# A change to a kernel

A Trainium2 kernel in raw Bass. Each change is traced through the code before it is run; then its result is given, and at the end why.

## The inputs

From the reference program:

~~~python
kernel_name = 'mk_adaln_attn_ffn_d1_seqx_r4_f1e08c'
~~~

The reference program's inputs, by name, type and shape:

~~~text
x: float32 [32, 64, 1024]
itok_B_0_15: int32 [32]
itok_B_0_7: int32 [32]
itok_B_2182_4065: int32 [32]
_lenS: int32 [32]
L0_cond_weights: float32 [16, 64, 64]
L0_attn_scales_q: float32 [8, 4096]
L0_attn_scales_k: float32 [8, 1024]
L0_attn_scales_v: float32 [8, 1024]
L0_attn_scales_o: float32 [32, 1024]
L0_attn_qw_q: int32 [1024, 4096]
L0_attn_qw_k: int32 [1024, 1024]
L0_attn_qw_v: int32 [1024, 1024]
L0_attn_qw_o: int32 [4096, 1024]
L0_cond2_W_sess: float32 [8, 64, 128]
L0_cond2_b_sess: float32 [8, 128]
L0_cond2_W2: float32 [128, 64]
L0_cond2_b2: float32 [64]
L0_ffn_W_base: float32 [1024, 1024]
L0_ffn_b_base: float32 [1024]
L0_ffn_W_router: float32 [8, 1024]
L0_ffn_A: float32 [8, 16, 1024]
L0_ffn_B: float32 [8, 1024, 16]
~~~

## The kernel

This version passes the check below. Parts that the changes do not touch are left out, as marked.

~~~python
import math
from contextlib import ExitStack
import concourse.bass as bass
from concourse import mybir
B, SEQ, H = 32, 64, 1024
TOK = B * SEQ
HD, NH, NKV = 128, 32, 8
REP = NH // NKV
HID, NEXP, RANK = 128, 8, 16
P = 128
KT = H // P
CH = 512
NC = TOK // CH
CB = CH // SEQ
CT = CH // P
NT = TOK // P
UNITS = ("k", 0, 1, 2, 3)
NU = len(UNITS)
LANES = ((0, (0, 2, 4)), (4, (1, 3)))
ROUNDS = 3 * KT
# ... lines 21 to 28 left out
PIECES = 2
INT_PIECES = 2 * NU
INT_BATCHES = ((0, 4), (4, 7), (7, 10))
W_BITS = 11
H_BITS = 14
QKV_DOWN = 2.0 ** -26
# ... lines 35 to 37 left out
WB_STATS = KT
WB_PIECES = 2 * KT
A_PIECES = 2
def build(nc, x, cond_rep, ids_rep, seq_rep, len_rep, cond_w, s_q, s_q_cols, s_o_cols, s_k, s_v, s_o, q_q, q_k, q_v, q_o,
# ... lines 42 to 44 left out
    ALU, ACT, X = mybir.AluOpType, mybir.ActivationFunctionType, mybir.AxisListType.X
# ... lines 46 to 48 left out
    with ctx:
        def sb(name, shape, dt):
            return ctx.enter_context(nc.sbuf_tensor(name, shape, dt))
        def pb(name, shape=(P, CH), dt=f32):
# ... lines 53 to 56 left out
        hid = sb("hid", [P, 2, KT, TOK], f16)
        INT_END = NU * KT * P
        V_END = INT_END + 2 * KT * P
        STAGE_END = V_END + 2 * CH
        OUT_END = STAGE_END + REP * H
        CB_END = OUT_END + 2 * REP * CH
        wts = sb("wts", [P, CB_END + 4096], f16)
        w_int = wts[:, 0:INT_END].rearrange("p (u k n) -> p u k n", u=NU, k=KT)
# ... lines 65 to 67 left out
        int_first = wts[:, STAGE_END:CB_END].bitcast(i32).rearrange("p (s n) -> p s n", n=CH)
        int_even = sb("int_even", [P, CH], i32)
        int_stage = [int_even[:, :], wts[:, V_END:STAGE_END].bitcast(i32)]
        spare = wts[:, CB_END:].bitcast(f32)
        wo_stage = [spare[:, CH * n:CH * (n + 1)].bitcast(i32).rearrange("p (h n) -> p h n", h=REP) for n in range(2)]
        o_raw, o_safe, o_inv, o_ratio, o_last = (spare[:, 1888 + 32 * n:1920 + 32 * n] for n in range(5))
        x1_first = wts[:, 0:STAGE_END].bitcast(f32).rearrange("p (i n) -> p i n", i=CT)
        sc_raw = sb("sc_raw", [P, NU * KT], f32)
        sc_safe = sb("sc_safe", [P, NU * KT], f32)
        sc_inv = sb("sc_inv", [P, NU * KT], f32)
        ratio = sb("ratio", [P, NU * KT], f32)
# ... lines 79 to 83 left out
        sm = work[:, 4608:5632].rearrange("p (h b s) -> p h b s", h=2, b=CB)
        wb_stage = [work[:, 2048:3072], work[:, 4608:5632]]
        qb = sb("qb", [P, 2, 2, CB, 2, SEQ], f16)
        kb = sb("kb", [P, 2, CH], f16)
        vb = sb("vb", [P, 2, CT, HD], f16)
        pp = sb("pp", [P, 2, CH], f16)
        pt = sb("pt", [P, 2, CT, P], f16)
        cb = sb("cb", [P, 2, REP, CH], f16)
        cbs = [cb, cb_odd]
        rmax = sb("rmax", [P, 2, CB], f32)
        rsum = sb("rsum", [P, 2, CB], f32)
        rinv = sb("rinv", [P, 2, CB], f32)
# ... lines 96 to 101 left out
        stat = sb("stat", [P, 17 + WB_STATS], f32)
        top = sb("top", [P, 17], f32)
        wbmax = stat[:, 17:17 + WB_STATS]
# ... lines 105 to 109 left out
        raw = hid[:, :, :, :].bitcast(f32).rearrange("p l k t -> p (l k t)")
        wc = cb[:, :, :, :].bitcast(f32).rearrange("p a h c -> p (a h c)").rearrange("p (i d) -> p i d", i=NT)
        pj = [pb("pj0"), pb("pj1")]
        sa, sbk, ex = pb("sa"), pb("sbk"), pb("ex")
        tp = pb("tp", (P, 2, CT, P), f16)
        cx = [pb("cx0"), pb("cx1")]
        score_bank = [sbk, sa]
        unit_bank = [pj[0], pj[1], ex, pj[0], pj[1]]
        out_bank = [sbk, sa]
        shared = tp[:, :, :, :].bitcast(f32).rearrange("p l t n -> p (l t n)")
        names = """consts_in idx_in stats_in stats2_in wc_zero
                   stat_w stat_x stat_c2 stat_wb stat_x1 top_w top_x top_c2 top_wb top_x1
                   scal w_scales_ready h_scale_ready scales_ready
                   cond_done cond_hi cond_split
# ... lines 124 to 127 left out
                   tp_done pt_copied pv_done ctx_hi ctx_split wb_read
# ... lines 129 to 133 left out
        S = {n: sem(n) for n in names.split()}
# ... lines 135 to 137 left out
        u_done = [sem(f"u_done{u}") for u in range(NU)]
        u_scaled = [sem(f"u_scaled{u}") for u in range(NU)]
        rope_hi = [sem(f"rope_hi{u}") for u in range(NU)]
        qk_ready = [sem(f"qk_ready{u}") for u in range(NU)]
# ... lines 142 to 146 left out
        int_first_in = [sem(f"int_first_in{b}") for b in range(len(INT_BATCHES))]
        x_in = [sem(f"x_in{c}") for c in range(NC)]
        wc_in = [sem(f"wc_in{c}") for c in range(NC)]
        wb_in = [sem("wb_in0"), sem("wb_in1")]
# ... lines 151 to 176 left out
        def xpart(c, part):
            return hid[:, part, :, CH * c:CH * (c + 1)]
        def source_dst(i, kh, part):
            return hid[:, part, 4 * kh:4 * kh + 4, P * i:P * (i + 1)]
# ... lines 181 to 197 left out
        SH, S4, IS4, ISH, A, QS, KS, F_SCORE, AV, F_OUT, M = 0, 4, 8, 12, 16, 20, 24, 28, 32, 36, 40
# ... lines 199 to 203 left out
        def col(n, k=1):
            return sc[:, n:n + k]
        UNIT_SCALE = {u: col(S4 + {"k": 1, "v": 2}.get(u, 0)) for u in UNITS}
        UNIT_SCALE = [col(S4 + 1)] + [col(S4)] * (NU - 1)
# ... lines 208 to 214 left out
        base_bank = [cx[0], cx[1], sa, ex]
        gate_bank = [sbk, pj[0]]
        h_bank = [[cx[0], cx[1]], [pj[0], pj[1]]]
# ... lines 218 to 224 left out
        def y_tile(c, t):
            return y[:, CT * c:CT * (c + 1), :].rearrange("p i n -> p (i n)")[:, CH * t:CH * (t + 1)]
        def x1_tile(i):
            return x1_first[:, i, :] if i < CT else y[:, i - CT, :]
        def x1_part(k):
            return x1_tile(k // 2)[:, 512 * (k % 2):512 * (k % 2) + 512]
        def rope_write(u, part):
            if u == 0:
                return kb[:, part, :].rearrange("p (b s) -> p b s", b=CB)
            return qb[:, (u - 1) // 2, part, :, (u - 1) % 2, :]
        def rope_sum_of(u):
            return ra[:, u % 2, :].rearrange("p (b s) -> p b s", b=CB)
        turn_bank = [pj[0], pj[1], ex]
        def piece_dst(i, part):
            return w_v[:, part, 4 * i:4 * i + 4, :].rearrange("p k n -> p (k n)")
# ... lines 240 to 249 stand in the diff
            return cx[e][:, :].rearrange("p (h j s) -> p j h s", h=2, s=SEQ)[:, j]
        def ctx_dst(c, h, e, part):
            return cbs[c % 2][:, part, 2 * h:2 * h + 2, :].rearrange("p h (j e s) -> p e (h j) s", e=2, s=SEQ)[:, e]
        ACT_CHUNKS = 2
        def load_cond(queue, i, odd, c):
            s = queue.value_load(cidx[0:1, ds(i * 2 + odd, 1)], min_val=0, max_val=15)
            queue.dma_start(wc[SEQ * odd:SEQ * (odd + 1), ds(i, 1), SEQ * odd:SEQ * (odd + 1)],
                            cond_w[ds(s, 1), :, :].rearrange("a c d -> c a d")).then_inc(wc_in[c], 16)
        @block.sync
        def _(sp):
            at = [0]
            def load_stats(src, n, name, place=raw):
                sp.dma_start(place[:, at[0]:at[0] + n], src).then_inc(S[name], 16)
# ... lines 263 to 269 left out
            def load_x(c):
                sp.dma_start(y[:, CT * c:CT * (c + 1), :],
                             x[CH * c:CH * (c + 1), :].rearrange("(i p) n -> p i n", p=P)).then_inc(x_in[c], 16)
            load_x(0)
            def load_piece(g, i):
# ... lines 275 to 277 left out
                scale = s_v[4 * i:4 * i + 4, ds(g * HD, HD)].partition_broadcast(P)
                need(sp, S["dq_scaled"], g * PIECES + (i - 1))
                sp.dma_start(stage[:, i, 0, :].bitcast(i32).rearrange(shape, k=4), src).then_inc(staged[i], 16)
                sp.dma_start(stage[:, i, 1, :].rearrange(shape, k=4), scale).then_inc(staged[i], 16)
# ... lines 282 to 299 left out
            def load_first_ints(b):
                for p in range(*INT_BATCHES[b]):
                    dst = int_first[:, p, :] if p < 8 else int_stage[p % 2]
                    sp.dma_start(dst.rearrange("p (k n) -> p k n", k=4), int_source(0, p)).then_inc(int_first_in[b], 16)
            def load_scales(g):
                src = s_q_cols[ds(g * HD, HD), :]
                if not isinstance(g, int):
                    sp.wait_ge(S["sc_step"], g * 4)
                sp.dma_start(sc_raw[:, :], src).then_inc(S["sc_raw_in"], 16)
            sp.wait_ge(S["idx_in"], 16)
            sp.wait_ge(S["wc_zero"], 1)
            for c in range(NC):
                with sp.Fori(CT * c, CT * (c + 1)) as i:
                    load_cond(sp, i, 0, c)
                    if c >= ACT_CHUNKS:
                        load_cond(sp, i, 1, c)
                if c + 1 < NC:
# ... lines 317 to 326 stand in the diff
            load_wo(0, 0)
            load_wo(0, 1)
            sp.wait_ge(S["w_ready"], PIECES)
            for k in range(WB_STATS):
                if k >= 2:
                    sp.wait_ge(S["wb_read"], k - 1)
                sp.dma_start(wb_stage[k % 2], w_base_t[P * k:P * (k + 1), :]).then_inc(wb_in[k % 2], 16)
            for t in range(2, KT):
                load_wo(0, t)
            with sp.Fori(1, NKV) as g:
                for p in range(INT_PIECES):
                    load_int(g, p)
                    if p == 1:
                        load_scales(g)
                for i in range(PIECES):
# ... lines 342 to 357 left out
            sp.wait_ge(S["w_ready"], PIECES * NKV)
# ... lines 359 to 367 left out
            for u in range(NU):
                sp.wait_ge(u_done[u], KT * NC * NKV)
            for c in range(NC):
# ... lines 371 to 373 left out
                sp.dma_start(dst, x[CH * c:CH * (c + 1), :].rearrange("(i p) n -> p i n", p=P)).then_inc(x_again[c], 16)
            sp.wait_ge(S["probs_split"], 2 * NKV * NC)
            for z in range(WB_PIECES + A_PIECES):
# ... lines 377 to 379 left out
                if z < A_PIECES:
                    dst = dst.rearrange("p (k n) -> p k n", k=4)
                    src = a_t[CH * z:CH * (z + 1), :].rearrange("(k p) n -> p k n", p=P)
# ... lines 383 to 398 left out
        def _(gp):
            gp.memset(wc, 0.0).then_inc(S["wc_zero"], 1)
# ... lines 401 to 406 left out
            for c in range(NC):
                gp.wait_ge(S["cond_done"], KT * (c + 1))
# ... lines 409 to 421 left out
        def _(dve):
# ... lines 423 to 427 left out
            def dequant_scale(g, i):
                slot = i % 2
                dve.wait_ge(staged[slot], 32 * g + 32)
                need(dve, S["w_ready"], PIECES * g + (i - 1))
                dve.scalar_tensor_tensor(out=w32[:, slot, :], in0=stage[:, slot, 0, :].bitcast(i32), scalar=-8.0,
                                         in1=stage[:, slot, 1, :], op0=ALU.add, op1=ALU.mult).then_inc(S["dq_scaled"], 1)
            def dequant_split(g, i):
                dve.wait_ge(S["dq_hi"], PIECES * g + (i + 1))
                dve.scalar_tensor_tensor(out=piece_dst(i, 1), in0=w32[:, i % 2, :], scalar=col(S4 + 2),
                                         in1=piece_dst(i, 0), op0=ALU.mult, op1=ALU.subtract).then_inc(S["w_ready"], 1)
            def absmax(to, src, axis=X):
                return dve.tensor_reduce(to, src, axis, ALU.max, apply_absolute_value=True)
            def pow2(scale, inverse, of, n, b, bits_up):
                link(dve.tensor_scalar_max(of, of, TINY))
                link(dve.tensor_single_scalar(bits[:, b:b + n], of.bitcast(i32), EXPONENT, ALU.bitwise_and))
                link(dve.tensor_scalar(col(scale, n).bitcast(i32), bits[:, b:b + n], -1.0, float((254 + bits_up) << 23), ALU.mult, ALU.add))
# ... lines 444 to 446 left out
            for n, size in ((T_CW, 512), (T_S4, 256), (T_S4 + 1, 64), (T_S4 + 2, 64), (T_S4 + 3, 256)):
                last = absmax(stat[:, n:n + 1], raw[:, at:at + size])
                at += size
            last.then_inc(S["stat_w"], 1)
            def scales_inverted(g):
                dve.wait_ge(S["sc_raw_in"], 16 * g + 16)
                dve.tensor_single_scalar(sc_inv[:, :].bitcast(i32), sc_raw[:, :].bitcast(i32), 0x7FFFFFFF,
                                         ALU.bitwise_and).then_inc(S["sc_step"], 1)
                dve.wait_ge(S["sc_step"], 4 * g + 1)
                for n, lo, hi in ((1, 0, KT), (0, KT, NU * KT)):
                    dve.tensor_scalar(sc_safe[:, lo:hi], sc_inv[:, lo:hi], col(FLOOR + n), col(FLOOR2 + n), ALU.is_lt,
                                      ALU.mult).then_inc(S["sc_step"], 1)
                dve.wait_ge(S["sc_step"], 4 * g + 3)
                dve.tensor_tensor(sc_safe[:, :], sc_safe[:, :], sc_raw[:, :], ALU.add).then_inc(S["sc_step"], 1)
                dve.wait_ge(S["sc_step"], 4 * g + 4)
                dve.reciprocal(sc_inv[:, :], sc_safe[:, :]).then_inc(S["sc_inv"], 1)
            def unit_ratios(g, first, end):
                dve.wait_ge(S["sc_inv"], g + 1)
                need(dve, S["u_read"], NU * NC * g + (end - NU))
                to, safe, inv = (t[:, :].rearrange("p (u k) -> p u k", u=NU) for t in (ratio, sc_safe, sc_inv))
                dve.tensor_tensor(to[:, first:end, 0:KT - 1], safe[:, first:end, 0:KT - 1], inv[:, first:end, 1:KT], ALU.mult)
                for u in range(first, end):
                    last = dve.tensor_scalar(to[:, u, KT - 1:KT], safe[:, u, KT - 1:KT], UNIT_SCALE[u], None, ALU.mult)
                last.then_inc(S["sc_ready"], 1)
# ... lines 471 to 488 left out
            def chunk_max(c):
                dve.wait_ge(x_in[c], 16)
                absmax(stat[:, T_X + c:T_X + c + 1], y[:, CT * c:CT * (c + 1), :].rearrange("p i n -> p (i n)")).then_inc(S["stat_x"], 1)
            def chunk_scale(c):
                dve.wait_ge(S["top_x"], c + 1)
                m = col(BOUND + c)
                link(dve.scalar_tensor_tensor(out=m, in0=top[:, T_X + c:T_X + c + 1], scalar=float(SEQ),
                                              in1=top[:, T_CW:T_CW + 1], op0=ALU.mult, op1=ALU.mult))
                pow2(SH + c, ISH + c, m, 1, 4 + c, H_BITS).then_inc(S["h_scale_ready"], 1)
                dve.wait_ge(S["h_scale_ready"], c + 1)
            dve.wait_ge(S["top_w"], 1)
            link(dve.tensor_copy(col(M, 4), top[:, T_S4:T_S4 + 4]))
            dve.tensor_scalar(col(FLOOR, 4), col(M, 4), 2.0 ** -60, 2.0 ** -120, ALU.mult, ALU.max)
            link(dve.tensor_scalar(col(FLOOR2, 4), col(M, 4), 2.0 ** -59, 2.0 ** -119, ALU.mult, ALU.max))
            pow2(S4, IS4, col(M, 4), 4, 0, W_BITS).then_inc(S["w_scales_ready"], 1)
# ... lines 504 to 529 stand in the diff
                link(dve.tensor_scalar(col(KS, NC), col(A, NC), col(IS4 + 1), HD ** -0.5, ALU.mult, ALU.mult))
                link(dve.tensor_tensor(col(F_SCORE, NC), col(QS, NC), col(KS, NC), ALU.mult))
                link(dve.tensor_scalar(col(AV, NC), col(A, NC), col(IS4 + 2), None, ALU.mult))
            def small_stats():
                dve.wait_ge(S["c2_in"], 16 * 11)
                absmax(stat[:, T_B2:T_B2 + 1], b2_t)
                dve.wait_ge(S["stats2_in"], 80)
                at = 0
                for n, size in ((T_A, 1024), (T_R, 64), (T_W2, 64), (T_WS, 512), (T_BS, 8)):
                    last = absmax(stat[:, n:n + 1], spare[:, at:at + size])
                    at += size
                last.then_inc(S["stat_c2"], 1)
            def small_scales():
                dve.wait_ge(S["top_wb"], 1)
# ... lines 544 to 548 left out
            def small_operands():
                for n, (dst, src, scale) in enumerate(small_parts()):
                    dve.wait_ge(S["small_hi"], n + 1)
                    dve.scalar_tensor_tensor(out=dst(1), in0=src, scalar=scale, in1=dst(0), op0=ALU.mult,
                                             op1=ALU.subtract).then_inc(S["small_split"], 1)
# ... lines 554 to 563 left out
            def rope_cos(p4, u):
                src = unit_bank[u][:, :].rearrange("p (b s) -> p b s", b=CB)
                last = KT * u + KT - 1
                dve.wait_ge(u_done[u], upto(p4, KT, KT))
                for slot_user in range(u % 2, NU, 2):
                    need(dve, qk_ready[slot_user], upto(p4, 1, int(slot_user < u)))
                dve.scalar_tensor_tensor(out=rope_sum_of(u), in0=src, scalar=ratio[:, last:last + 1], in1=tables(cos_t, CB),
                                         op0=ALU.mult, op1=ALU.mult)
            def rope_sin(p4, u):
                half = HD // 2
                b = rb[:, :].rearrange("p (b s) -> p b s", b=CB)
                src = unit_bank[u][:, :].rearrange("p (b s) -> p b s", b=CB)
                last = KT * u + KT - 1
                need(dve, S["rope_sum"], upto(p4, NU, u))
                dve.scalar_tensor_tensor(out=b[0:half], in0=src[half:HD], scalar=ratio[half:HD, last:last + 1],
                                         in1=sin_t[half:HD, :].unsqueeze(1).broadcast_to([half, CB, SEQ]), op0=ALU.mult, op1=ALU.mult)
                dve.scalar_tensor_tensor(out=b[half:HD], in0=src[0:half], scalar=ratio[0:half, last:last + 1],
                                         in1=sin_t[0:half, :].unsqueeze(1).broadcast_to([half, CB, SEQ]), op0=ALU.mult,
                                         op1=ALU.mult).then_inc(S["u_read"], 1)
            def v_split(p4):
                dve.wait_ge(S["v_hi"], upto(p4, 1, 1))
                dve.scalar_tensor_tensor(out=vb[:, 1, :, :].rearrange("p t d -> p (t d)"), in0=shared, scalar=QKV_DOWN,
                                         in1=vb[:, 0, :, :].rearrange("p t d -> p (t d)"), op0=ALU.mult,
                                         op1=ALU.subtract).then_inc(S["v_read"], 1)
            def soft_mask(p4, h):
                dve.wait_ge(S["scores_done"], upto(p4, 2, h + 1))
                need(dve, S["probs_split"], upto(p4, 2, h - 1))
                dve.scalar_tensor_tensor(out=sm[:, h, :, :], in0=shared.rearrange("p (b s) -> p b s", b=CB),
                                         scalar=col(F_SCORE + p4[1]), in1=tables(mask_t, CB), op0=ALU.mult,
# ... lines 593 to 596 left out
            def soft_norm(p4, h):
# ... lines 598 to 603 left out
                dve.scalar_tensor_tensor(out=sm[:, h, :, :], in0=sm[:, h, :, :], scalar=P_UP,
                                         in1=rinv[:, h, :].unsqueeze(2).broadcast_to([P, CB, SEQ]), op0=ALU.mult,
                                         op1=ALU.mult).then_inc(S["probs"], 1)
            def rope_high(p4, u):
                dve.wait_ge(S["rope_sum"], upto(p4, NU, u + 1))
                need(dve, S["scores_done"], upto(p4, 2, 0))
                dve.tensor_copy(rope_write(u, 0), rope_sum_of(u)).then_inc(rope_hi[u], 1)
# ... lines 611 to 614 left out
            def rope_add(p4, u):
                dve.wait_ge(S["u_read"], upto(p4, NU, u + 1))
                dve.tensor_tensor(ra[:, u % 2, :], ra[:, u % 2, :], rb[:, :], ALU.add).then_inc(S["rope_sum"], 1)
            def rope_split(p4, u):
                dve.wait_ge(rope_hi[u], upto(p4, 1, 1))
                dve.tensor_tensor(rope_write(u, 1), rope_sum_of(u), rope_write(u, 0), ALU.subtract).then_inc(qk_ready[u], 1)
            def soft_shift(p4, h):
                dve.wait_ge(S["rowmaxed"], upto(p4, 2, h + 1))
                dve.tensor_tensor(sm[:, h, :, :], sm[:, h, :, :], rmax[:, h, :].unsqueeze(2).broadcast_to([P, CB, SEQ]),
                                  ALU.subtract).then_inc(shifted[h], 1)
            def prob_split(p4, h):
                dve.wait_ge(S["probs_hi"], upto(p4, 2, h + 1))
                dve.tensor_tensor(pp[:, 1, :], sm[:, h, :, :].rearrange("p b s -> p (b s)"), pp[:, 0, :],
                                  ALU.subtract).then_inc(S["probs_split"], 1)
# ... lines 629 to 633 left out
            def ctx_lo(p4, h):
                for e in range(2):
                    dve.wait_ge(S["ctx_hi"], upto(p4, 4, 2 * h + e + 1))
                    last = dve.scalar_tensor_tensor(out=ctx_dst(p4[1], h, e, 1), in0=ctx_src(e), scalar=1.0 / P_UP,
                                                    in1=ctx_dst(p4[1], h, e, 0), op0=ALU.mult, op1=ALU.subtract)
# ... lines 639 to 660 left out
            def int_piece(g, p):
                u, half = p // 2, p % 2
                dve.wait_ge(int_in[p % 2], 16 * NU * g + 16 * (p // 2 + 1 - NU))
# ... lines 664 to 674 left out
            def x1_max(k):
                dve.wait_ge(S["x1_added"], k + 1)
                return absmax(x1max[:, k:k + 1], x1_part(k))
            dve.wait_ge(S["consts_in"], 64)
            def step(p4, ahead, out4, between, pieces):
# ... lines 680 to 686 left out
                rope_high(p4, 4)
# ... lines 688 to 721 left out
                if ahead:
                    rope_high(ahead, 0)
# ... lines 724 to 728 left out
                if ahead:
# ... lines 730 to 732 left out
                    rope_high(ahead, 1)
# ... lines 734 to 748 left out
                if ahead:
                    rope_cos(ahead, 3)
                    rope_high(ahead, 2)
# ... lines 752 to 766 left out
            def group(g, first=False, last=False):
# ... lines 768 to 774 left out
                def next_scales(what, n):
                    if what == "rope" and n == 1:
                        scales_inverted(g + 1)
                    elif what == "rope" and n == 2:
                        unit_ratios(g + 1, 0, 3)
                def next_values(what, n):
                    if what == "rope" and n == NU - 1:
                        unit_ratios(g + 1, 3, NU)
                    elif what == "out" and n == 1:
                        dequant_scale(g + 1, 0)
                        dequant_scale(g + 1, 1)
                    elif what == "out" and n == 4:
                        dequant_split(g + 1, 0)
                        dequant_split(g + 1, 1)
                def int_pieces(i):
                    if i < NU - 1:
                        int_piece(g + 1, 2 * i)
                        int_piece(g + 1, 2 * i + 1)
                def last_int_pieces(i):
                    if i == NU - 1:
                        int_piece(g + 1, 2 * i)
                        int_piece(g + 1, 2 * i + 1)
                def wo_pieces(i):
                    if i < NU - 1:
# ... lines 799 to 804 left out
                        if n == 1:
                            small_stats()
                        if n:
                            x1_add(n - 1)
                            x1_max(n - 1)
                    elif what == "end":
                        x1_add(YT - 1)
                        x1_max(YT - 1)
                        small_scales()
                for c in range(NC):
                    if last:
                        between = (out_scales, nothing, nothing, finish)[c]
                    else:
                        between = (out_scales, nothing, next_scales, next_values)[c]
# ... lines 819 to 835 stand in the diff
            group(0, first=True)
            with dve.Fori(1, NKV - 1) as g:
                group(g)
            group(NKV - 1, last=True)
            end4 = (NKV - 1, NC - 1)
            for t in range(YT):
                x1_add(YT + 2 * t)
                x1_max(YT + 2 * t)
                x1_add(YT + 2 * t + 1)
                x1_max(YT + 2 * t + 1)
                add_out(end4, t)
            small_operands()
            mask_sessions()
            for k in range(3 * YT, NC * YT):
# ... lines 850 to 855 left out
            dve.tensor_copy(bias_t, ex[:, 0:B]).then_inc(S["bias_ready"], 1)
# ... lines 857 to 863 left out
            def h2_lo(i):
                for e in range(2):
                    for th in range(2):
                        dve.wait_ge(S["h2_hi"], 4 * i + 2 * e + th + 1)
                        t = slice(512 * th, 512 * th + 512)
                        dve.scalar_tensor_tensor(out=h2[i % 2][:, 1, e, t], in0=g32[:, e, t], scalar=col(SH2),
                                                 in1=h2[i % 2][:, 0, e, t], op0=ALU.mult, op1=ALU.subtract).then_inc(S["h2_split"], 1)
            def wf_lo(z):
                dve.wait_ge(S["wf_hi"], z + 1)
                dve.scalar_tensor_tensor(out=wf_dst(z, 1), in0=wstage[:, z % 2, :], scalar=wf_scale(z), in1=wf_dst(z, 0),
                                         op0=ALU.mult, op1=ALU.subtract).then_inc(S["wf_split"], 1)
# ... lines 875 to 883 left out
            def source_lo(i):
                for kh in range(2):
                    dve.wait_ge(S["xf_hi"], 2 * i + kh + 1)
                    dve.tensor_tensor(source_dst(i, kh, 1), src_tmp[i % 2][kh].rearrange("p (k t) -> p k t", k=4),
                                      source_dst(i, kh, 0), ALU.subtract).then_inc(S["xf_split"], 1)
# ... lines 889 to 923 left out
            step_of(dve.tensor_tensor(le, lg, l1.unsqueeze(2).broadcast_to([P, NT, NEXP]), ALU.subtract))
# ... lines 925 to 935 left out
            for c in range(NC):
                dve.wait_ge(S["wexp_done"], c + 1)
                dve.scalar_tensor_tensor(out=hw[:, CH * c:CH * (c + 1)], in0=hw[:, CH * c:CH * (c + 1)], scalar=col(F_LORA),
# ... lines 939 to 948 left out
        def _(act):
            def dequant_hi(g, i):
                act.wait_ge(S["dq_scaled"], PIECES * g + (i + 1))
                need(act, S["v_done"], NC * g)
                act.activation(piece_dst(i, 0), w32[:, i, :], ACT.Copy, scale=col(S4 + 2)).then_inc(S["dq_hi"], 1)
            def first_int(p):
                u, half = p // 2, p % 2
                batch = [n for n, (lo, hi) in enumerate(INT_BATCHES) if lo <= p < hi][0]
                act.wait_ge(int_first_in[batch], 16 * (INT_BATCHES[batch][1] - INT_BATCHES[batch][0]))
                src = int_first[:, p, :] if p < 8 else int_stage[p % 2]
                act.activation(w_int[:, u, 4 * half:4 * half + 4, :].rearrange("p k n -> p (k n)"), src,
                               ACT.Copy, bias=-8.0).then_inc(S["int_ready"], 1)
            act.wait_ge(S["idx_in"], 16)
            act.wait_ge(S["wc_zero"], 1)
# ... lines 963 to 982 stand in the diff
                    act.wait_ge(S["sc_ready"], 2 * g + (1 if u < 3 else 2))
                act.wait_ge(u_done[u], upto(p4, KT, j + 1))
                act.activation(unit_bank[u][:, :], unit_bank[u][:, :], ACT.Copy,
                               scale=ratio[:, KT * u + j:KT * u + j + 1]).then_inc(u_scaled[u], 1)
            def rescale_out(p4, t, h):
                g, c = p4
                if c == 0 and h == 0:
                    act.wait_ge(S["o_ready"], 2 * g + 2)
                act.wait_ge(o_done[t % 2], upto(p4, CT * REP, REP * (t // 2) + h + 1))
                act.activation(out_bank[t % 2][:, :], out_bank[t % 2][:, :], ACT.Copy,
                               scale=o_ratio[:, REP * t + h:REP * t + h + 1]).then_inc(o_scaled[t % 2], 1)
            def v_hi(p4):
                act.wait_ge(S["v_done"], upto(p4, 1, 1))
                need(act, S["pv_done"], upto(p4, 2, 0))
                act.activation(vb[:, 0, :, :].rearrange("p t d -> p (t d)"), shared, ACT.Copy,
                               scale=QKV_DOWN).then_inc(S["v_hi"], 1)
# ... lines 999 to 1001 left out
            def ctx_hi(p4, h):
# ... lines 1003 to 1005 left out
                for e in range(2):
                    act.activation(ctx_dst(p4[1], h, e, 0), ctx_src(e), ACT.Copy, scale=1.0 / P_UP).then_inc(S["ctx_hi"], 1)
            def rope_high(p4, u):
                act.wait_ge(S["rope_sum"], upto(p4, NU, u + 1))
                need(act, S["scores_done"], upto(p4, 2, 0))
                act.activation(rope_write(u, 0), rope_sum_of(u), ACT.Copy).then_inc(rope_hi[u], 1)
            def prob_high(p4, h):
                act.wait_ge(S["probs"], upto(p4, 2, h + 1))
                need(act, S["tp_done"], upto(p4, 2, h))
                act.activation(pp[:, 0, :], sm[:, h, :, :].rearrange("p b s -> p (b s)"), ACT.Copy).then_inc(S["probs_hi"], 1)
            def step(p4, ahead, out4, more):
# ... lines 1017 to 1118 left out
                    rescale_out(out4, 7, 2)
                if ahead:
                    rope_high(ahead, 3)
                    rescale(ahead, 4, 6)
            def group(g, first=False, last=False):
                def nothing():
                    pass
                def next_values():
                    dequant_hi(g + 1, 0)
                    dequant_hi(g + 1, 1)
                for c in range(NC):
                    ahead = (g, c + 1) if c + 1 < NC else (None if last else (g + 1, 0))
                    step((g, c), ahead, None if first and c == 0 else (g, c - 1), next_values if c == NC - 1 and not last else nothing)
            for r in range(ROUNDS):
# ... lines 1133 to 1140 stand in the diff
            group(NKV - 1, last=True)
            for t in range(0, YT, 2):
                for h in range(REP - 1):
                    rescale_out((NKV - 1, NC - 1), t, h)
                    rescale_out((NKV - 1, NC - 1), t + 1, h)
            act.wait_ge(S["scales_ready"], 1)
            for dst, src, scale in small_parts():
                act.activation(dst(0), src, ACT.Copy, scale=scale).then_inc(S["small_hi"], 1)
            act.wait_ge(S["bias_ready"], 1)
            def wf_hi(z):
                act.wait_ge(wf_in[z % 2], 16 * (z // 2 + 1))
                act.activation(wf_dst(z, 0), wstage[:, z % 2, :], ACT.Copy, scale=wf_scale(z)).then_inc(S["wf_hi"], 1)
            def source_hi(i):
                for kh in range(2):
                    act.wait_ge(S["src_ready"], 2 * i + kh + 1)
                    act.activation(source_dst(i, kh, 0), src_tmp[i % 2][kh].rearrange("p (k t) -> p k t", k=4),
                                   ACT.Copy).then_inc(S["xf_hi"], 1)
            def copy_lora(c):
                act.wait_ge(S["lora_done"], CT * (c + 1))
                act.activation(hw[:, CH * c:CH * (c + 1)], ex[:, :], ACT.Copy).then_inc(S["lora_copied"], 1)
            for i in range(NT):
# ... lines 1162 to 1172 left out
                for n, (e, th) in enumerate(tiles):
                    act.wait_ge(S["gelu_done"], 4 * i + n + 1)
                    act.activation(h2[i % 2][:, 0, e, 512 * th:512 * th + 512], g32[:, e, 512 * th:512 * th + 512],
                                   ACT.Copy, scale=col(SH2)).then_inc(S["h2_hi"], 1)
                wf_hi(i)
                if i >= 2:
                    source_hi(i - 2)
                if i >= CT and i % CT == 2:
                    copy_lora(i // CT - 1)
            wf_hi(NT)
            source_hi(NT - 2)
            for z in range(NT + 1, A_PIECES + WB_PIECES):
                wf_hi(z)
            source_hi(NT - 1)
            copy_lora(NC - 1)
            act.wait_ge(S["route"], 3)
            act.activation(le, le, ACT.Exp).then_inc(S["route_exp"], 1)
# ... lines 1190 to 1206 stand in the diff
                if j == 0:
                    need(pe, S["u_read"], upto(p4, NU, (-1, 0, -2, 1, 2)[u]))
                else:
                    pe.wait_ge(u_scaled[u], upto(p4, KT - 1, j))
                if j % 4 == 0:
                    pe.wait_ge(S["int_ready"], INT_PIECES * g + (2 * u + j // 4 + 1))
                bank = unit_bank[u]
                mm(bank[:, :], w_int[:, u, j, :], hid[:, 0, j, CH * c:CH * (c + 1)], start=j == 0, stop=False,
                   skip_group_check=True)
                mm(bank[:, :], w_int[:, u, j, :], hid[:, 1, j, CH * c:CH * (c + 1)], start=False, stop=True,
                   skip_group_check=True).then_inc(u_done[u], 1)
            def value_block(p4, i):
                g, c = p4
                if i == 0:
                    pe.wait_ge(S["w_ready"], g * PIECES + PIECES)
                    need(pe, S["pt_copied"], upto(p4, 2, 0))
                for k in range(KT):
                    for lw, lh in PARTS:
                        last = mm(shared[:, P * i:P * (i + 1)], hid[:, lw, k, CH * c + P * i:CH * c + P * (i + 1)],
# ... lines 1226 to 1229 left out
            def scores(p4, h):
# ... lines 1231 to 1236 left out
                for b in range(CB):
                    for lq, lk in PARTS:
                        last = mm(shared[:, SEQ * b:SEQ * (b + 1)], qb[:, h, lq, b, :, :].rearrange("p h s -> p (h s)"),
# ... lines 1240 to 1251 left out
            def weigh_values(p4, h):
# ... lines 1253 to 1255 left out
                for j in range(CT):
                    for lv, lp in PARTS:
                        for e in range(2):
                            rows = slice(SEQ * e, SEQ * (e + 1))
                            last = mm(ctx_columns(e, j), vb[rows, lv, j, :],
# ... lines 1261 to 1263 left out
            def out_quantum(p4, t, h):
# ... lines 1265 to 1274 left out
                mm(out_bank[lane][:, :], w_out[:, h, P * t:P * (t + 1)], cbs[c % 2][:, 0, h, :], start=h == 0, stop=False,
                   skip_group_check=True)
                mm(out_bank[lane][:, :], w_out[:, h, P * t:P * (t + 1)], cbs[c % 2][:, 1, h, :], start=False, stop=True,
                   skip_group_check=True).then_inc(o_done[lane], 1)
            def turn(k):
# ... lines 1280 to 1283 left out
                if k == 0:
                    pe.wait_ge(S["u_read"], NU * NC * NKV)
# ... lines 1286 to 1288 left out
                for j in range(CT):
                    last = mm(turn_bank[k % len(turn_bank)][:, P * j:P * (j + 1)],
# ... lines 1291 to 1428 left out
                if out4:
                    out_quantum(out4, 7, 2)
                if ahead:
                    value_block(ahead, 2)
                    quantum(ahead, 4, 6)
                if out4:
                    out_quantum(out4, 7, 3)
                    after(7)
                if ahead:
                    value_block(ahead, 3)
                    quantum(ahead, 4, 7)
            def group(g, first=False, last=False):
                def nothing(t):
                    pass
# ... lines 1443 to 1455 stand in the diff
            group(NKV - 1, last=True)
            end4 = (NKV - 1, NC - 1)
            for m in range(CT):
                for h in range(REP):
                    out_quantum(end4, 2 * m, h)
                    out_quantum(end4, 2 * m + 1, h)
                    turn(YT + REP * m + h)
            for k in range(3 * YT, NC * YT):
                turn(k)
            pe.wait_ge(S["onehot_made"], 1)
            pe.wait_ge(S["x1_added"], NC * YT)
            mm(ex[:, 0:B], bs_t, hot_t, start=True, stop=True).then_inc(S["bias_done"], 1)
            pe.wait_ge(S["wsess_masked"], 1)
            def hidden2(i):
                for e in range(2):
                    rows = slice(SEQ * e, SEQ * (e + 1))
                    for th in range(2):
                        if i:
                            pe.wait_ge(S["gelu_done"], 4 * (i - 1) + 2 * e + th + 1)
                        mm(h_bank[e][th][:, :], ws[rows, i, :], x1_tile(i)[rows, 512 * th:512 * th + 512],
                           start=True, stop=True).then_inc(S["hid_done"], 1)
            def sources(i):
                pe.wait_ge(S["h2_split"], 4 * (i + 1))
                for kh in range(2):
                    if i:
                        pe.wait_ge(S["src_biased"], 2 * (i - 1) + kh + 1)
                    for kk in range(4):
                        for e in range(2):
                            k = 4 * kh + kk
                            at = SEQ * (2 * kk + e)
                            for lh, lw in PARTS:
                                last = mm(score_bank[kh][:, at:at + SEQ], h2[i % 2][:, lh, e, P * k:P * (k + 1)], w2h[:, lw, :],
                                          start=(lh, lw) == (0, 0), stop=(lh, lw) == (1, 0))
                    last.then_inc(S["src_done"], 1)
            def route_and_lora(i):
                c, i0 = i // CT, i % CT
                tokens = slice(P * i0, P * (i0 + 1))
# ... lines 1493 to 1495 left out
                for k in range(KT):
                    for lx, lw in PARTS:
                        last = mm(lg_bank[:, NEXP * i:NEXP * (i + 1)], xpart(c, lx)[:, k, tokens], wrh[:, lw, k, :],
# ... lines 1499 to 1502 left out
                for k in range(KT):
                    for la, lx in PARTS:
                        last = mm(ex[:, tokens], a16[:, la, k, :], xpart(c, lx)[:, k, tokens],
# ... lines 1506 to 1518 left out
            def base(n):
# ... lines 1520 to 1522 left out
                for k in range(KT):
                    for lx, lw in PARTS:
                        mm(base_bank[n % 4][:, :], xpart(c, lx)[:, k, P * i:P * (i + 1)], wb16[lw][:, k, n0:n0 + 512],
                           start=(k == 0 and (lx, lw) == (0, 0)), stop=False)
            def add_lora(n):
                t, n0 = n // 2, 512 * (n % 2)
                mm(base_bank[n % 4][:, :], hw[:, P * t:P * (t + 1)], bc_t[:, n0:n0 + 512], start=False,
# ... lines 1530 to 1536 left out
            for c in range(NC):
                if c >= 2:
                    pe.wait_ge(S["lora_ready"], c - 1)
                for i in range(CT):
                    last = mm(gate_bank[c % 2][:, P * i:P * (i + 1)], gates[:, CT * c + i, :, :].rearrange("p e r -> p (e r)"),
# ... lines 1542 to 1548 left out
def kernel(x, itok_B_0_15, itok_B_0_7, itok_B_2182_4065, _lenS, L0_cond_weights, L0_attn_scales_q,
# ... lines 1550 to 1565 left out
    arrays = {
# ... lines 1567 to 1573 left out
        "sqc_d": lay(np.concatenate([np.asarray(L0_attn_scales_k).reshape(KT, NKV, 1, HD),
                                     np.asarray(L0_attn_scales_q).reshape(KT, NKV, REP, HD)], 2).transpose(1, 3, 2, 0)).reshape(NKV * HD, NU * KT),
# ... lines 1576 to 1595 left out
~~~

## The check

Each version is built for the chip and then run in the instruction-level simulator with its race detector on. The run must end, and the outputs must be finite and agree with the reference within bounds. A version can fail by a data race, a semaphore race, a deadlock, NaN or inf, wrong values, a read of memory that it has not written, or a refusal by the build. The simulator fills memory that was never written with NaN and refuses most reads of bytes that still belong to an earlier tile.

## Change 1, to the kernel above

~~~diff
--- before.py
+++ after.py
@@ -240,10 +240,10 @@
         def small_parts():
             return ((lambda part: w2h[:, part, :], w2_t, col(SC2 + 2)),
                     (lambda part: wrh[:, part, :, :].rearrange("p k e -> p (k e)"), small[:, 256:320], col(SC2 + 1)))
-        cond_banks = [pj[0], pj[1], ex, cx[0], cx[1], sa, sbk]
-        cond_banks = [pj[0], pj[1], ex, cx[0], cx[1], sa, sbk]
+        cond_first = [pj[0], pj[1], ex, cx[0], cx[1], sa, sbk, cx[0]]
+        cond_later = [cx[1], sa, sbk, cx[0]]
         def cond_bank(n):
-            return cond_banks[n % len(cond_banks)]
+            return cond_first[n] if n < KT else cond_later[n % 4]
         def ctx_src(e):
             return cx[e][:, :].rearrange("p (m s) -> p m s", s=SEQ)
         def ctx_columns(e, j):
@@ -317,10 +317,11 @@
                     load_x(c + 1)
                 if c == 0:
                     load_scales(0)
+                if c < len(INT_BATCHES):
+                    load_first_ints(c)
+                if c == 1:
                     load_piece(0, 0)
                     load_piece(0, 1)
-                if c < len(INT_BATCHES):
-                    load_first_ints(c)
             for dst, src in ((cos_t, rope_cos), (sin_t, rope_sin), (mask_t, neg_mask), (id16, ident16)):
                 sp.dma_start(dst[:, :], src).then_inc(S["consts_in"], 16)
             load_out_scales(0)
@@ -504,26 +505,19 @@
             dve.wait_ge(S["w_scales_ready"], 1)
             chunk_max(0)
             chunk_scale(0)
-            for c in range(NC):
-                for k in range(KT):
-                    n = c * KT + k
-                    if k == (KT // 4 if c == 0 else 0) and c + 1 < NC:
-                        chunk_max(c + 1)
-                    dve.wait_ge(S["cond_hi"], n + 1)
-                    t = slice(CH * c, CH * (c + 1))
-                    dve.scalar_tensor_tensor(out=hid[:, 1, k, t], in0=cond_bank(n)[:, :], scalar=col(SH + c),
-                                             in1=hid[:, 0, k, t], op0=ALU.mult, op1=ALU.subtract).then_inc(S["cond_split"], 1)
-                if c == 0:
-                    scales_inverted(0)
-                    unit_ratios(0, 0, 3)
-                    unit_ratios(0, 3, NU)
-                if c + 1 < NC:
-                    chunk_scale(c + 1)
-                if c == 0:
-                    dequant_scale(0, 0)
-                    dequant_scale(0, 1)
-                    dequant_split(0, 0)
-                    dequant_split(0, 1)
+            def cond_lo(n):
+                c, k = n // KT, n % KT
+                t = slice(CH * c, CH * (c + 1))
+                dve.wait_ge(S["cond_hi"], n + 1)
+                dve.scalar_tensor_tensor(out=hid[:, 1, k, t], in0=cond_bank(n)[:, :], scalar=col(SH + c),
+                                         in1=hid[:, 0, k, t], op0=ALU.mult, op1=ALU.subtract).then_inc(S["cond_split"], 1)
+            for n in range(KT):
+                cond_lo(n)
+            scales_inverted(0)
+            unit_ratios(0, 0, 3)
+            unit_ratios(0, 3, NU)
+            chunk_max(1)
+            chunk_scale(1)
             def score_factors():
                 link(dve.tensor_scalar(col(A, NC), col(ISH, NC), 1.0 / QKV_DOWN, None, ALU.mult))
                 link(dve.tensor_scalar(col(QS, NC), col(A, NC), col(IS4), None, ALU.mult))
@@ -819,17 +813,37 @@
                     pieces = (wo_pieces, no_pieces, no_pieces if last else int_pieces, no_pieces if last else last_int_pieces)[c]
                     ahead = (g, c + 1) if c + 1 < NC else (None if last else (g + 1, 0))
                     step((g, c), ahead, None if first and c == 0 else (g, c - 1), between, pieces)
-            score_factors()
-            for u in range(NU - 1):
+            def first_rope(u):
                 rope_cos((0, 0), u)
                 rope_sin((0, 0), u)
                 rope_add((0, 0), u)
                 if u in (0, 1, 2):
                     rope_high((0, 0), u)
                 rope_split((0, 0), u)
-                for k in (2 * u, 2 * u + 1):
-                    dve.wait_ge(wb_in[k % 2], 16 * (k // 2 + 1))
-                    absmax(wbmax[:, k:k + 1], wb_stage[k % 2]).then_inc(S["wb_read"], 1)
+            def wb_max(k):
+                dve.wait_ge(wb_in[k % 2], 16 * (k // 2 + 1))
+                absmax(wbmax[:, k:k + 1], wb_stage[k % 2]).then_inc(S["wb_read"], 1)
+            for r in range(ROUNDS):
+                cond_lo(KT + r)
+                if r == 5:
+                    chunk_max(2)
+                    chunk_scale(2)
+                if r == 10:
+                    dequant_scale(0, 0)
+                    dequant_scale(0, 1)
+                    dequant_split(0, 0)
+                    dequant_split(0, 1)
+                if r == 13:
+                    chunk_max(3)
+                    chunk_scale(3)
+                if r in (8, 12, 16):
+                    first_rope(r // 4 - 2)
+                if r >= 20:
+                    wb_max(r - 20)
+            score_factors()
+            first_rope(3)
+            for k in range(4, WB_STATS):
+                wb_max(k)
             dve.wait_ge(S["wb_read"], WB_STATS)
             dve.reduce_max(stat[:, T_WB:T_WB + 1], wbmax, X).then_inc(S["stat_wb"], 1)
             dve.wait_ge(S["y_zero"], NC)
@@ -963,20 +977,16 @@
             for c in range(ACT_CHUNKS):
                 with act.Fori(CT * c, CT * (c + 1)) as i:
                     load_cond(act, i, 1, c)
-            for c in range(NC):
+            def cond_high(n):
+                c, k = n // KT, n % KT
                 act.wait_ge(S["h_scale_ready"], c + 1)
-                for k in range(KT):
-                    n = c * KT + k
-                    act.wait_ge(S["cond_done"], n + 1)
-                    act.activation(hid[:, 0, k, CH * c:CH * (c + 1)], cond_bank(n)[:, :], ACT.Copy,
-                                   scale=col(SH + c)).then_inc(S["cond_hi"], 1)
-                act.wait_ge(S["w_scales_ready"], 1)
-                if c == 0:
-                    for i in range(PIECES):
-                        dequant_hi(0, i)
-                else:
-                    for p in range(*INT_BATCHES[c - 1]):
-                        first_int(p)
+                act.wait_ge(S["cond_done"], n + 1)
+                act.activation(hid[:, 0, k, CH * c:CH * (c + 1)], cond_bank(n)[:, :], ACT.Copy,
+                               scale=col(SH + c)).then_inc(S["cond_hi"], 1)
+            for n in range(KT):
+                cond_high(n)
+            for p in range(2):
+                first_int(p)
             def rescale(p4, u, j):
                 g, c = p4
                 if c == 0 and j == 0:
@@ -1133,8 +1143,14 @@
                 for u, j in quanta(r):
                     if j < KT - 1:
                         rescale((0, 0), u, j)
-                if r in (22,):
-                    rope_high((0, 0), {22: 3}[r])
+                cond_high(KT + r)
+                if r % 4 >= 2 and r < 16:
+                    first_int(2 + 2 * (r // 4) + r % 4 - 2)
+                if r == 10:
+                    act.wait_ge(S["w_scales_ready"], 1)
+                    dequant_hi(0, 0)
+                    dequant_hi(0, 1)
+            rope_high((0, 0), 3)
             group(0, first=True)
             with act.Fori(1, NKV - 1) as g:
                 group(g)
@@ -1190,17 +1206,17 @@
         @block.tensor
         def _(pe):
             mm = nc.tensor.matmul
-            for c in range(NC):
-                pe.wait_ge(x_in[c], 16)
-                pe.wait_ge(wc_in[c], 16 * CB)
-                for k in range(KT):
-                    n = c * KT + k
-                    if n >= len(cond_banks):
-                        pe.wait_ge(S["cond_split"], n - len(cond_banks) + 1)
-                    for i in range(CT):
-                        last = mm(cond_bank(n)[:, P * i:P * (i + 1)], y[:, CT * c + i, P * k:P * (k + 1)],
-                                  wc[:, CT * c + i, :], start=True, stop=True)
-                    last.then_inc(S["cond_done"], 1)
+            def cond(n):
+                c, k = n // KT, n % KT
+                if k == 0:
+                    pe.wait_ge(x_in[c], 16)
+                    pe.wait_ge(wc_in[c], 16 * CB)
+                if n >= KT - 1:
+                    pe.wait_ge(S["cond_split"], n - 3)
+                for i in range(CT):
+                    last = mm(cond_bank(n)[:, P * i:P * (i + 1)], y[:, CT * c + i, P * k:P * (k + 1)],
+                              wc[:, CT * c + i, :], start=True, stop=True)
+                last.then_inc(S["cond_done"], 1)
             PARTS = ((0, 0), (0, 1), (1, 0))
             def quantum(p4, u, j):
                 g, c = p4
@@ -1443,13 +1459,17 @@
                 for c in range(NC):
                     step((g, c), (g, c + 1) if c + 1 < NC else (None if last else (g + 1, 0)),
                          None if first and c == 0 else (g, c - 1), turn if last and c == NC - 1 else nothing)
-            pe.wait_ge(S["consts_in"], 64)
-            pe.wait_ge(S["cond_split"], NC * KT)
+            for n in range(KT):
+                cond(n)
+            pe.wait_ge(S["cond_split"], KT)
             for r in range(ROUNDS):
                 for u, j in quanta(r):
                     quantum((0, 0), u, j)
+                cond(KT + r)
                 if r >= ROUNDS - CT:
                     value_block((0, 0), r - (ROUNDS - CT))
+            pe.wait_ge(S["consts_in"], 64)
+            pe.wait_ge(S["cond_split"], NC * KT)
             group(0, first=True)
             with pe.Fori(1, NKV - 1) as g:
                 group(g)
~~~

### Trace

1. Hunks in order.
   - Bank list: `cond_first` (pj0, pj1, ex, cx0, cx1, sa, sbk, cx0) serves n<8; `cond_later` (cx1, sa, sbk, cx0) serves the rest.
   - Sync: `load_piece(0, ·)` moves from c=0 to c=1, after the integer batch.
   - DVE: `cond_lo(n)`. Chunk 0 runs first, then scales, ratios and chunk 1's scale; chunks 1 to 3 move into 24 rounds with dequant, ropes 0 to 2 and four `wb_max` calls.
   - ACT: `cond_high(n)` likewise; `first_int` and `dequant_hi` move into rounds; `rope_high` of unit 3 moves after them.
   - PE: `cond(n)` waits `cond_split >= n-3` from n=7; the rounds start at `cond_split >= 8`; the `consts_in` and full `cond_split` waits move after the rounds.

2. Bank reuse. Does `n - 3` release the right bank? n=7 uses cx0, last used by n=3; the wait is cond_split>=4, so split 3 is done. n=8: cx1, last n=4, wait 5. n=9: sa, n=5, wait 6. n=10: sbk, n=6, wait 7. n=11: cond_later[3]=cx0, n=7, wait 8. n=12: cx1, n=8, wait 9. n=31: cx0, n=27, wait 28. Each split reads after `cond_hi`, so ACT's read is covered too. Closed.

3. Do the rounds' quanta collide with condition banks? `unit_bank` is pj0, pj1, ex, pj0, pj1. Later condition banks are cx1, sa, sbk, cx0, disjoint from these. pj0, pj1 and ex held n=0, 1, 2, and PE waits `cond_split` 8 before round 0. `value_block` in rounds 20 to 23 writes `shared`, which lives in tp. The Trainium skill states that two engines on one bank and quadrant collide; here no two share a bank without a semaphore.

4. `quanta` is defined in lines left out; LANES ((0,(0,2,4)),(4,(1,3))) gives units 0, 2, 4 in rounds 0-7, 8-15, 16-23, and units 1, 3 in 4-11 and 12-19, which fits ROUNDS=24. Unit 3 re-enters pj0 at round 12 and needs u_read>=1, raised by `first_rope(0)` on DVE at r=8, after u_done[0]=8 (PE round 7). Unit 4 enters pj1 at round 16 and needs u_read>=2, from r=12, whose u_done[1]=8 comes at PE round 11. `first_rope(2)` at r=16 needs PE round 15. No loop forms.

5. Are the integers ready? ACT does p=0, 1 before the rounds; then r=2, 3 give p=2, 3; r=6, 7 give 4, 5; r=10, 11 give 6, 7; r=14, 15 give 8, 9. PE needs int_ready 1 at r=0, 2 and 3 at r=4, 4 and 5 at r=8, 6 and 7 at r=12, 8 and 9 at r=16, 10 at r=20. Each need is met by an earlier ACT round. Repeated batch waits ask for the batch's full count (64, 48, 48), so partial DMA completions cannot satisfy them.

6. Three-engine deadlock test at round r. PE does quanta, then cond(8+r), which waits cond_split>=5+r, that is DVE `cond_lo(4+r)`, at the head of DVE round r-4. ACT rescales round r, then `cond_high(8+r)` after cond_done 9+r. DVE `cond_lo(8+r)` follows ACT. Of ACT's round r, PE round r+1 needs only the rescales. At r=10 DVE has done `cond_lo(18)`, issues both `dequant_scale` and waits dq_hi; ACT at r=10 does `cond_high(18)`, `first_int(6)`, then waits w_scales_ready and dq_scaled. DVE has already supplied those. At r=20 PE waits w_ready 2, given at DVE r=10. Runs through.

7. Scales. Chunk 1 is scaled before the rounds; chunk 2 at r=5 and first used at r=8 (n=16); chunk 3 at r=13 and used at r=16 (n=24). `chunk_scale` ends with its own h_scale_ready wait, so `cond_lo` reads a completed SH column. The GPSIMD code that raises top_x is left out. If it has to pass cond_done 16 before chunk 2, PE's cond(15) needs only cond_split 12, while DVE has 14 at r=5; that ordering also proceeds.

8. Could GPSIMD clear y under `chunk_max`? It waits cond_done 8(c+1); cond(8c+7) waits cond_split 8c+4, which follows `cond_lo(8c+3)`, hence h_scale_ready c+1, hence the max over y of chunk c. For c=0 this is n=7 waiting 4. Ordered.

9. Ratios. `scales_inverted(0)` waits sc_raw_in, loaded on sync at c=0. The Trainium skill warns that a same-engine read after write needs a semaphore. `rope_cos` reads `ratio` on DVE, but its u_done wait passes through u_scaled and ACT's sc_ready wait, so the write is complete.

10. Rope operands. `consts_in` 64 is awaited on DVE before `step` is defined, hence before the rounds; sync raises it with no PE dependency on the lines printed. Sum slot 0 for unit 2 waits qk_ready[0]>=1, done at r=8; rb reuse waits rope_sum. Unit 3's high part is on ACT after its loop; DVE calls `first_rope(3)` after its own loop, and ACT's rounds need nothing from it. PE's moved `consts_in` wait still precedes the group, and no printed round instruction uses id16.

11. Scratch in `work`. Lines 79 to 83, with stage, w32, ra and rb, are left out. Could the wb loads reach live data? Sync waits w_ready 2 before writing wb_stage, so the dequant reads on ACT and DVE are finished; reloads wait wb_read. `wb_max` 0 to 3 run at r=20 to 23 and 4 to 7 after, all eight once, before sm is used by the group. Sync's wait on w_ready does not depend on wb_read, so no cycle. Dequant now follows a rope; overlap of stage with ra cannot be checked directly, but the steady code also interleaves `dequant_scale` with ropes in `step`.

12. hid. PE reads chunk 0 columns while ACT and DVE write chunks 1 to 3, disjoint columns; `quantum` for chunk 1 starts in the group after cond_split 32. Landing slots of `int_first` are in the STAGE_END:CB_END region; later writers there on DVE come after rope_hi[3], which ACT raises after every `first_int`. The wc storage in cb is read by PE's last cond, and both ACT and DVE pass n=31 before context writes. All closed.

13. Weighing. No fault was found. The riskiest new access is PE writing a four-bank ring (cx1, sa, sbk, cx0) while ACT and DVE still drain it amid the quanta; `pe.wait_ge(S["cond_split"], n - 3)` closes it for each n. The residue is in left-out code: GPSIMD order and `work` layout. The forecast is that the check passes.

Verdict before the run: it passes the check (chance of passing: 84 in 100).

### Result

The version passed the check. It also gave the right result on a Trainium2 chip.

## Why change 1 passed

A near version deadlocked:

~~~text
DeadlockException: Deadlock detected!
simulate(): machine quiescent with 25 timeline(s) still parked — deadlock:
  core 0 I-280: parked on SemWait { wait: SyncWait { sync_type: semaphore, id: 156, ant_name: Some("wb_read"), wait_mode: sem_ge_imm, wait_value: Some(4), wait_reg: None }, receive_overhead_ns: 0 }
  core 0 I-4011: parked on SemWait { wait: SyncWait { sync_type: semaphore, id: 138, ant_name: Some("rope_sum"), wait_mode: sem_ge_imm, wait_value: Some(4), wait_reg: None }, receive_overhead_ns: 8 }
[cut]
~~~

From that version to this one:

~~~diff
--- before.py
+++ after.py
@@ -1151,6 +1151,5 @@
                     dequant_hi(0, 0)
                     dequant_hi(0, 1)
-                if r in (22,):
-                    rope_high((0, 0), {22: 3}[r])
+            rope_high((0, 0), 3)
             group(0, first=True)
             with act.Fori(1, NKV - 1) as g:
~~~

The tightest place is unit 3's rope across ACT and DVE. DVE runs `first_rope(3)` only after its 24 rounds. The last of these, r=23, begins with `cond_lo(31)`, which waits `cond_hi` 32. ACT raises that increment in its own round 23, in `cond_high(31)`. ACT's `rope_high((0, 0), 3)` waits `rope_sum` 4, which only `first_rope(3)` supplies. It now stands after ACT's loop, so all 32 `cond_hi` increments can come first.

The near version kept `if r in (22,):` inside the loop. After `cond_high(30)`, ACT parked there with `cond_hi` at 31. DVE then could not pass `cond_lo(31)` to reach `first_rope(3)`. The message prints the wait on `rope_sum` 4, I-4011, likely ACT's. It also prints `wb_read` 4, I-280, likely sync's: DVE had run `wb_max` for r=20, 21 and 22, so the count was 3, and `wb_max(3)` follows the blocked `cond_lo(31)`. The `cond_hi` wait falls in the cut part, so that link is read from the code.

The deciding rule comes from the code: each queue stops at its wait, so an increment placed behind that wait cannot release it. The message agrees. The passing version also gave the right result on the chip; the near version on a chip is not run.

The trace in hindsight. Step 10 decided it: "Unit 3's high part is on ACT after its loop; DVE calls `first_rope(3)` after its own loop, and ACT's rounds need nothing from it." That is the order the near version broke. Step 6 supplies the round-by-round order around it, and step 2's bank counts recompute.



Steps 4 (`quanta`), 7 (GPSIMD raising top_x), 11 (layout of `work`) and 12 (writers to the `int_first` region other than DVE) rest partly on left-out lines. The simulator pass settles these doubts for its race detector, and the chip gave a right result; neither shows the hidden lines themselves.

To carry over. When one engine's single steps are spread into rounds that depend on another engine round by round, check that each wait placed inside a round is met by an increment that comes before the partner's next need from this engine, here `rope_sum` 4 against `cond_hi` 32.
